# A change to a kernel

A Trainium2 kernel in raw Bass. Each change is traced through the code before it is run; then its result is given, and at the end why.

## The inputs

From the reference program:

~~~python
kernel_name = 'mk_prb_d1_jaxref_r4_e74d09'
~~~

The reference program's inputs, by name, type and shape:

~~~text
L0_attn_x: float32 [4, 2048, 256]
L0_attn_Wq: float32 [256, 256]
L0_attn_bq: float32 [256]
L0_attn_Wk: float32 [256, 256]
L0_attn_bk: float32 [256]
L0_attn_Wv: float32 [256, 256]
L0_attn_bv: float32 [256]
L0_attn_Wo: float32 [256, 256]
L0_attn_bo: float32 [256]
L0_ffn_k0: bool [512, 1024]
L0_ffn_k1: bool [1024, 1024]
L0_ffn_k2: bool [1024, 256]
L0_ffn_s0: float32 []
L0_ffn_s1: float32 []
L0_ffn_s2: float32 []
~~~

## The kernel

This version passes the check below. Parts that the changes do not touch are left out, as marked.

~~~python
from contextlib import ExitStack
import numpy as np
import concourse.bass as bass
from concourse import mybir
ALU = mybir.AluOpType
ACT = mybir.ActivationFunctionType
AX = mybir.AxisListType
F32 = mybir.dt.float32
F32R = mybir.dt.float32r
BF16 = mybir.dt.bfloat16
U8 = mybir.dt.uint8
I32 = mybir.dt.int32
P = 128
B, N, D, H = 4, 2048, 256, 16
DH = D // H
T = B * N
G = B * H
F = 1024
C = 512
NC = T // C
CB = N // C
TT = C // P
DT = D // P
FT = F // P
KT = N // P
PARTS = 2
AUG = 3 * DH
ROWS = AUG + PARTS
EPS = 1e-5
ADDED = 2
SCALE = 1.0 / float(np.sqrt(np.float32(D)))
SAFE = 40.0
THETA = 10000.0
HEADS = 4
PASSES = G // HEADS
STEPS = HEADS * KT
PBUF = 4
BANKS = 3
FFN_FROM = 2
PIECES = 4
ACT_TURN = 25
SPLIT_AT = 44
SUMS = 2 * FT
GROUPS = SUMS + TT
def turns(with_projection):
    tasks = [(n, m, 1.0) for n in range(FT) for m in range(2 * DT)]
    if with_projection:
        tasks += [(GROUPS + t, m, 2.0) for t in range(TT) for m in range(DT)]
    tasks += [(FT + n, m, 1.0) for n in range(FT) for m in range(2 * FT)]
    tasks += [(SUMS + t, m, 0.5) for t in range(TT) for m in range(2 * FT)]
    size = {n: max(m for k, m, _ in tasks if k == n) + 1 for n, _, _ in tasks}
    rate = sum(cost for _, _, cost in tasks) / STEPS
    by_step, ends, spent, at = [], [], 0.0, 0
    for s in range(STEPS + FFN_FROM):
        turn = []
        while at < len(tasks) and (spent < rate * (s + 1 - FFN_FROM) - 1e-6 or s == STEPS + FFN_FROM - 1):
            turn.append(tasks[at][:2])
            spent += tasks[at][2]
            at += 1
        by_step.append(turn)
        ends.append([n for n, m in turn if m == size[n] - 1])
    order = [n for end in ends for n in end]
    return by_step, ends, {n: k for k, n in enumerate(order)}
TURNS, ENDS, ORDER = zip(*(turns(p) for p in (False, True)))
def groups_before(i, projects):
    return (GROUPS + TT) * i - CB * TT if projects else GROUPS * i
def ahead(b, r, n):
    return (b, r + n) if r + n < CB else (b + 1, r + n - CB)
def exists(last_batch, r, n):
    return not last_batch or r + n < CB
def prepare(nc, a, w, scratch):
    ctx = ExitStack()
    with ctx:
        def sb(name, shape, dt):
            return ctx.enter_context(nc.sbuf_tensor(name, shape, dt))
        def sem(name):
            return ctx.enter_context(nc.semaphore(name))
# ... lines 78 to 111 left out
        size = sb("size", [P, 3], F32)
# ... lines 113 to 124 left out
        ps_t = ctx.enter_context(nc.psum_tensor("ps_t", [P, DT, C], F32))
        ps_p = ctx.enter_context(nc.psum_tensor("ps_p", [P, 2, C], F32))
        ps_v = ctx.enter_context(nc.psum_tensor("ps_v", [P, TT, D], F32))
        ps_n = ctx.enter_context(nc.psum_tensor("ps_n", [P, 2, C], F32))
# ... lines 129 to 178 left out
        def _(sp):
# ... lines 180 to 182 left out
            for n, name in enumerate(("bq", "bk")):
                sp.dma_start(bqk[:, n], a[name].rearrange("(m p) -> p m", p=P), allow_slow_non_contiguous=True).then_inc(weights_loaded, 16)
            sp.dma_start(per_head_f[:], a["per_head"]).then_inc(weights_loaded, 16)
            sp.dma_start(wv[:], a["Wv"].rearrange("(k p) n -> p k n", p=P)).then_inc(weights_loaded, 16)
# ... lines 187 to 200 left out
            with sp.Fori(0, B) as b:
                for r in range(CB):
# ... lines 203 to 205 left out
                    for j in range(4):
# ... lines 207 to 210 left out
                        sp.wait_ge(parts_ready, 16 * b + (4 * r + j + 3))
                        sp.dma_start((q_out if j < DT else k_out)[b, j % DT, r], parts[:, j % 2].bitcast(F32)).then_inc(parts_stored[j % 2], 16)
            sp.wait_ge(fill_ready, 2)
            sp.dma_start(scratch["shift"][0], fill[:].bitcast(F32)).then_inc(fill_stored, 16)
# ... lines 215 to 220 left out
        def _(act):
            for u in range(2):
                act.dma_start(x_chunk[:, u], x_c[0, u]).then_inc(chunk_loaded[u], 16)
            def deviation(n, u):
                act.wait_ge(var_ready, n + 1)
                nc.scalar.activation(std[:, u], var[:, u], ACT.Sqrt, bias=eps[:, 0:1], scale=1.0 / D).then_inc(std_ready, 1)
            def normalise(b, r):
                u = r % 2
                act.wait_ge(ln_ready, 4 * b + (r + 1))
                act.wait_ge(xn_used, 4 * b + (r + 1))
                for t in range(TT):
                    last = nc.scalar.activation(xn[:, u, t], x_chunk[:, u, t], ACT.Identity,
                                                bias=shift_ln[:, u, t:t + 1], scale=rstd[:, u, t:t + 1])
                last.then_inc(xn_ready, 1)
            def load_x(b, r, then):
                u = r % 2
                act.wait_ge(xn_ready, 4 * b + (r + 1))
                act.dma_start(x_chunk[:, u], x_c[then[0], then[1]]).then_inc(chunk_loaded[u], 16)
            def transposed(b, r):
                u = r % 2
                act.wait_ge(xn_used, 4 * b + (r + 3))
                act.wait_ge(xnT_stored[u], 32 * b + 16 * (r // 2 + 1))
                nc.scalar.activation(xnT[:, u].rearrange("p k n -> p (k n)"), ps_t[:].rearrange("p k n -> p (k n)"),
                                     ACT.Copy).then_inc(xnT_ready, 1)
# ... lines 245 to 291 left out
            def turn(b, r):
                u = r % 2
                pe.wait_ge(xn_ready, 4 * b + (r + 1))
                for t in range(TT):
                    for k in range(DT):
                        last = nc.tensor.transpose(ps_t[:, k, t * P:(t + 1) * P], xn[:, u, t, k * P:(k + 1) * P], ident[:])
                last.then_inc(xn_used, 1)
# ... lines 299 to 356 left out
        def _(dve):
            steps = [0]
            def done(ins, on=None):
                steps[0] += 1
                ins.then_inc(bound_step, 1)
                dve.wait_ge(bound_step, steps[0])
# ... lines 363 to 386 left out
            def factors(bb, rr):
                u, n = rr % 2, 4 * bb + rr
                dve.wait_ge(std_ready, n + 1)
                nc.vector.reciprocal(rstd[:, u], std[:, u]).then_inc(rstd_done, 1)
                dve.wait_ge(rstd_done, n + 1)
                nc.vector.scalar_tensor_tensor(out=shift_ln[:, u], in0=mean2[:, u], scalar=-0.5, in1=rstd[:, u],
                                               op0=ALU.mult, op1=ALU.mult).then_inc(ln_ready, 1)
# ... lines 394 to 397 left out
            def swap(b, n):
                dve.wait_ge(qk_ready, 16 * b + (n + 1))
                dve.wait_ge(turn_done, 16 * b + (n + 7))
                dve.sem_inc(swap_begun, 1)
                nc.vector.stream_shuffle(swapped[:, n % 2], qk[:, n % 8], [i ^ 1 for i in range(32)]).then_inc(swap_done, 1)
            def keep_norms(b, r):
                dve.wait_ge(norm_done, 4 * b + (r + 2))
                dve.wait_ge(norm_used, 4 * b + (r + 2))
                nc.vector.tensor_tensor(norms[:], norms[:], ps_n[:, r % 2], ALU.max).then_inc(norm_used, 1)
            def split(b, n):
                x, p = turned[:, n % 2], parts[:, n % 2]
                if n % 4 == ADDED:
                    dve.wait_ge(turn_done, 16 * b + (n + 8))
                    dve.wait_ge(turn_step, 32 * b + (2 * n + 2))
                    dve.wait_ge(parts_ready, 16 * b + (n + 1))
                    nc.vector.tensor_tensor(x, by_cos[:, n % 2], swapped[:, n % 2], ALU.add).then_inc(turn_done, 1)
                dve.wait_ge(turn_done, 16 * b + (n + 9))
                dve.wait_ge(parts_stored[n % 2], 128 * b + 16 * (n // 2 + 1))
                nc.vector.tensor_copy(p[:, 0], x).then_inc(split_step, 1)
                dve.wait_ge(split_step, 16 * b + (n + 1))
                nc.vector.tensor_tensor(p[:, 1], x, p[:, 0].bitcast(F32), ALU.subtract).then_inc(parts_ready, 1)
            def bound_scores():
                dve.wait_ge(worst_turned, 1)
                done(nc.vector.tensor_copy(worst_row[:], ps_t[0:1, 0, 0:P]))
                done(nc.vector.tensor_tensor(prod[:], worst_row[:, 0:P // 2], worst_row[:, P // 2:P], ALU.mult))
                nc.vector.tensor_reduce(bound2[:], prod[:], AX.X, ALU.max).then_inc(bound2_ready, 1)
                dve.wait_ge(bound2_ready, 1)
                nc.vector.tensor_scalar(w["loose"][:], bound2[:], (SAFE / SCALE) ** 2, 0.0, ALU.is_le, ALU.is_equal).then_inc(fill_ready, 1)
            def spread_bound():
                dve.wait_ge(bound_spread, 1)
                done(nc.vector.tensor_scalar(bcol[:], ps_t[0:G, 1, 0:1], -1.0, None, ALU.mult))
                nc.vector.tensor_scalar(fill[:], zero[:].bitcast(F32), bcol[:, 0:1], None, ALU.add).then_inc(fill_ready, 1)
            def batch(b, last_batch):
                for r in range(CB):
# ... lines 432 to 441 left out
                    if not another:
                        keep_norms(b, r)
                        dve.wait_ge(norm_used, NC + 2)
                        nc.vector.tensor_reduce(worst[:], norms[:], AX.X, ALU.max).then_inc(worst_ready, 1)
                        split(b, n + 2)
                        bound_scores()
# ... lines 448 to 461 left out
            dve.wait_ge(ffn_loaded, 16 * 6)
            nc.vector.tensor_tensor(d0[:], k0[:, 0:DT], k0[:, DT:2 * DT], ALU.subtract).then_inc(d0_ready, 1)
            done(nc.vector.tensor_scalar(sign2[:], s_in[:], 0.0, 2.0, ALU.is_ge, ALU.mult))
            done(nc.vector.tensor_scalar(sign[:], sign2[:], -1.0, None, ALU.add))
# ... lines 466 to 468 left out
            done(nc.vector.tensor_tensor(w["scale"][:], scale01[:], s_in[:, 2:3], ALU.mult))
            nc.vector.tensor_scalar(sign_n[:], sign[:], -1.0, None, ALU.mult).then_inc(signs_ready, 1)
            with dve.Fori(0, B - 1) as b:
                batch(b, False)
            batch(B - 1, True)
def maxima(nc, w, scratch):
    ctx = ExitStack()
    with ctx:
        def sb(name, shape, dt):
            return ctx.enter_context(nc.sbuf_tensor(name, shape, dt))
        def sem(name):
            return ctx.enter_context(nc.semaphore(name))
# ... lines 481 to 484 left out
        ps = ctx.enter_context(nc.psum_tensor("ps_max", [P, 2, N], F32))
# ... lines 486 to 494 left out
        def _(sp):
            loose = sp.value_load(w["loose"][0:1, 0:1], min_val=0, max_val=1)
            with sp.If(loose > 0):
                with sp.Fori(0, G) as g:
                    sp.wait_ge(scores_ready, KT * g + KT)
                    k_head, q_head = heads_of(scratch)
                    sp.dma_start(k_rows[0:2 * DH, :].bitcast(F32), k_head[g]).then_inc(rows_loaded, 16)
# ... lines 502 to 505 left out
                    for n in range(PARTS):
                        sp.dma_start(shift_out[g, n], parts[:, n].bitcast(F32), allow_slow_non_contiguous=True).then_inc(shift_stored, 16)
                sp.wait_ge(shift_stored, 16 * PARTS * (G + 1))
        @block.tensor
        def _(pe):
            loose = pe.value_load(w["loose"][0:1, 0:1], min_val=0, max_val=1)
            with pe.If(loose > 0):
                pe.sem_inc(scores_ready, KT)
                with pe.Fori(0, G) as g:
                    pe.wait_ge(rows_loaded, 16 * 4 * g + 16 * 4)
                    for t in range(KT):
                        pe.wait_ge(scores_used, KT * g + (t + 1))
                        for c in range(CB):
                            last = nc.tensor.matmul(ps[:, t % 2, c * C:(c + 1) * C], q_rows[:, t * P:(t + 1) * P],
                                                    k_rows[:, c * C:(c + 1) * C], start=True, stop=True)
                        last.then_inc(scores_ready, 1)
                pe.wait_ge(scores_used, KT * G + 2)
        @block.vector
        def _(dve):
            loose = dve.value_load(w["loose"][0:1, 0:1], min_val=0, max_val=1)
            with dve.If(loose > 0):
                dve.sem_inc(scores_used, 2)
                dve.sem_inc(shift_stored, 16 * PARTS)
                with dve.Fori(0, G) as g:
                    for t in range(KT):
                        dve.wait_ge(scores_ready, KT * g + (KT + t + 1))
                        nc.vector.tensor_reduce(least[:, t:t + 1], ps[:, t % 2], AX.X, ALU.max, negate=True).then_inc(scores_used, 1)
                    dve.wait_ge(scores_used, KT * g + (KT + 2))
                    dve.wait_ge(shift_stored, 16 * PARTS * g + 16 * PARTS)
                    nc.vector.tensor_copy(parts[:, 0], least[:]).then_inc(split_step, 1)
                    dve.wait_ge(split_step, g + 1)
                    nc.vector.tensor_tensor(parts[:, 1], least[:], parts[:, 0].bitcast(F32), ALU.subtract).then_inc(shift_ready, 1)
GROUP_ROWS = P // 2
LOADS = 2 * (2 + 4)
def heads_of(scratch):
    return (scratch[name].rearrange("a (g d) n -> g a d n", d=DH) for name in ("k", "q"))
def load_rows(sp, scratch, g, q_rows, k_rows, loaded):
    k_head, q_head = heads_of(scratch)
    shift = scratch["shift"].rearrange("a g (h w n) -> g w a h n", w=2, n=C)
    q_half = scratch["q"].rearrange("a (g d) (h w n) -> g a w d h n", d=DH, w=2, n=C)
    for w in range(2):
        at = GROUP_ROWS * w
        sp.dma_start(k_rows[at:at + 2 * DH, :].bitcast(F32), k_head[g]).then_inc(loaded, 16)
        sp.dma_start(k_rows[at + 2 * DH:at + AUG, :].bitcast(F32), k_head[g, 0]).then_inc(loaded, 16)
        sp.dma_start(q_rows[at:at + DH].bitcast(F32), q_half[g, 0, w]).then_inc(loaded, 16)
        sp.dma_start(q_rows[at + DH:at + 2 * DH].bitcast(F32), q_half[g, 0, w]).then_inc(loaded, 16)
        sp.dma_start(q_rows[at + 2 * DH:at + AUG].bitcast(F32), q_half[g, 1, w]).then_inc(loaded, 16)
        sp.dma_start(q_rows[at + AUG:at + ROWS].bitcast(F32), shift[g, w]).then_inc(loaded, 16)
def attend(nc, a, w, scratch, out):
    ctx = ExitStack()
    with ctx:
        def sb(name, shape, dt):
            return ctx.enter_context(nc.sbuf_tensor(name, shape, dt))
        def sem(name):
            return ctx.enter_context(nc.semaphore(name))
# ... lines 561 to 566 left out
        xT = sb("xT", [P, DT, C], F32)
        xT_hi = sb("xT_hi", [P, DT, C], F32R)
        xT_lo = sb("xT_lo", [P, DT, C], F32R)
        h1_hi = sb("h1_hi", [P, FT, C], F32R)
        h1_lo = sb("h1_lo", [P, FT, C], F32R)
        h2_hi = sb("h2_hi", [P, FT, C], F32R)
        h2_lo = sb("h2_lo", [P, FT, C], F32R)
        rest = sb("rest_sum", [P, TT, D], F32)
        bo = sb("bo", [P, D], F32)
        wo = sb("wo", [P, DT, D], F32)
        bv = sb("bv", [P, DT], F32)
        headsT = sb("headsT", [P, DT, C], F32)
        y = sb("y", [P, TT, D], F32)
        bv_wide = y[:, 0].rearrange("p (k n) -> p k n", k=DT)
        last_headsT = probs[:, :, 0:DT * C].rearrange("p r (k n) -> p r k n", k=DT)
        last_y = probs[:, :, DT * C:DT * C + TT * D].rearrange("p r (t d) -> p r t d", t=TT)
        ps_s = ctx.enter_context(nc.psum_tensor("ps_s", [P, 2, 2, C], F32))
        ps_o = ctx.enter_context(nc.psum_tensor("ps_o", [P, C], F32))
        ps_f = ctx.enter_context(nc.psum_tensor("ps_f", [P, BANKS, C], F32))
        rows_loaded = [sem(f"rows_loaded{u}") for u in range(2)]
# ... lines 587 to 590 left out
        y_loaded = sem("y_loaded")
# ... lines 592 to 603 left out
        sums_spread = sem("sums_spread")
        sums_inverted = sem("sums_inverted")
        heads_ready = sem("heads_ready")
        heads_stored = [sem(f"heads_stored{u}") for u in range(2)]
        xT_high = sem("xT_high")
        xT_split = sem("xT_split")
        group_done = sem("group_done")
        high_ready = sem("high_ready")
        group_used = sem("group_used")
        rest_ready = sem("rest_ready")
        rest_stored = sem("rest_stored")
        y_stored = sem("y_stored")
        last_done = sem("last_done")
        last_ready = sem("last_ready")
# ... lines 618 to 626 left out
        def _(sp):
            def load_head(g, u):
                load_rows(sp, scratch, g, q_rows[:, u], k_rows[:, u], rows_loaded[u])
            def load_v(g, u):
                sp.dma_start(v_ones[:, u, :, 0:DH], v_src[g]).then_inc(v_loaded[u], 16)
            def store_head(i, j):
                u = j % 2
                sp.wait_ge(heads_ready, HEADS * i + (j + 1))
                for c in range(CB):
                    sp.dma_start(out_rows[HEADS * i + j, :, c * C:(c + 1) * C], heads[32 * c:32 * c + DH, u]).then_inc(heads_stored[u], 16)
            def one_pass(b, r, last):
                i = CB * b + r
                projects = not (type(b) is int and b == 0)
                sp.wait_ge(rest_stored, 16 * i + 16)
                sp.sem_inc(turn_begun, 1)
                sp.dma_start(rest[:], x_src[b, r]).then_inc(x_loaded, 16)
                if projects:
                    for u in range(2):
                        sp.wait_ge(heads_stored[u], 2 * 16 * CB * CB * b + 16 * CB)
                        sp.sem_inc(turn_begun, 1)
                    sp.wait_ge(y_stored, 16 * i - 16 * (CB - 1))
                    sp.sem_inc(turn_begun, 1)
                    sp.dma_start(headsT[:], heads_src[b - 1, r]).then_inc(y_loaded, 16)
                    sp.dma_start(y[:], rest_out[b - 1, r]).then_inc(y_loaded, 16)
                for j in range(HEADS):
                    u = j % 2
                    if not last or j < 2:
                        sp.wait_ge(scores_ready, 2 * STEPS * i + 2 * KT * (j + 1))
                        load_head(HEADS * i + (j + 2), u)
                        sp.wait_ge(pv_done, STEPS * i + (KT * (j + 1) + PBUF))
                        sp.sem_inc(turn_begun, 1)
                        load_v(HEADS * i + (j + 2), u)
                    if j == 1 and not last:
                        sp.wait_ge(xT_split, i + 1)
                        sp.sem_inc(turn_begun, 1)
                        sp.dma_start(xT[:], xT_src[b, r + 1] if r < CB - 1 else xT_src[b + 1, 0]).then_inc(xT_loaded, 16)
                    if j == 2 and projects:
                        sp.wait_ge(group_used, groups_before(i, True) + (ORDER[True][GROUPS + TT - 1] + 1 + BANKS))
                        sp.sem_inc(turn_begun, 1)
                        sp.dma_start(y_out[b - 1, r], y[:]).then_inc(y_stored, 16)
                    if j >= 1:
                        store_head(i, j - 1)
                sp.wait_ge(group_used, groups_before(i, projects) + (len(ORDER[projects]) + BANKS))
                sp.sem_inc(turn_begun, 1)
                sp.dma_start(rest_out[b, r], rest[:]).then_inc(rest_stored, 16)
                store_head(i, HEADS - 1)
            sp.wait_ge(rows_set, 1)
            load_head(0, 0)
            sp.dma_start(bo[:], a["bo"].rearrange("(o n) -> o n", o=1).broadcast_to([P, D])).then_inc(consts_loaded, 16)
            sp.dma_start(bv[:], a["bv"].rearrange("(k p) -> p k", p=P), allow_slow_non_contiguous=True).then_inc(consts_loaded, 16)
            sp.dma_start(wo[:], a["Wo"].rearrange("(k p) n -> p k n", p=P)).then_inc(consts_loaded, 16)
            load_v(0, 0)
            sp.dma_start(xT[:], xT_src[0, 0]).then_inc(xT_loaded, 16)
            load_head(1, 1)
            load_v(1, 1)
# ... lines 682 to 690 left out
            for r in range(CB):
                one_pass(B - 1, r, r == CB - 1)
            sp.wait_ge(rest_stored, 16 * (PASSES + 1))
            for u in range(2):
                sp.wait_ge(heads_stored[u], 16 * CB * (G // 2 + 1))
# ... lines 696 to 703 left out
        def _(act):
            def exponentials(i, s):
                for half in range(2):
                    act.wait_ge(scores_ready, 2 * STEPS * i + (2 * s + half + 1))
                    if half == 0:
                        act.wait_ge(pv_done, STEPS * i + (s + 1))
                    nc.scalar.activation(probs[:, s % PBUF, half * 2 * C:(half + 1) * 2 * C],
                                         ps_s[:, half].rearrange("p c n -> p (c n)"), ACT.Exp, scale=SCALE).then_inc(probs_ready, 1)
            for s in range(ACT_TURN):
                exponentials(0, s)
# ... lines 714 to 719 left out
        def _(pe):
            def scores(i, s, half):
                j, t = s // KT, s % KT
                u = j % 2
                if t == 0 and half == 0:
                    pe.wait_ge(rows_loaded[u], 16 * LOADS * 2 * i + 16 * LOADS * (j // 2 + 1))
                pe.wait_ge(probs_ready, 2 * STEPS * i + (2 * s + half + 1))
                for w in range(2):
                    rows = slice(GROUP_ROWS * w, GROUP_ROWS * w + ROWS)
                    last = nc.tensor.matmul(ps_s[:, half, w], k_rows[rows, u, t * P:(t + 1) * P],
                                            q_rows[rows, u, half], start=True, stop=True)
                last.then_inc(scores_ready, 1)
            def weigh(i, s):
                j, t = s // KT, s % KT
                u = j % 2
                if t == 0 and s == 0:
                    pe.wait_ge(ones_set, 1)
                if t == 0:
                    pe.wait_ge(v_loaded[u], 32 * i + 16 * (j // 2 + 1))
                    pe.wait_ge(raw_ready, HEADS * i + (j + 2))
                pe.wait_ge(probs_ready, 2 * STEPS * i + (2 * s + 4))
                for c in range(CB):
                    last = nc.tensor.matmul(ps_o[32 * c:32 * c + 2 * DH], v_ones[:, u, t], probs[:, s % PBUF, c * C:(c + 1) * C],
                                            start=(t == 0), stop=(t == KT - 1))
                last.then_inc(pv_done, 1)
            def beside(i, projects, n, m):
                k_th = ORDER[projects][n]
                before = groups_before(i, projects)
                bank = k_th % BANKS
                if m == 0:
                    pe.wait_ge(group_used, before + (k_th + 2 if k_th < BANKS - 1 else k_th + 1))
                    if n == 0:
                        pe.wait_ge(xT_split, i + 1)
                    if n == FT or n == SUMS:
                        pe.wait_ge(group_used, before + (ORDER[projects][n - 2] + 1 + BANKS))
                    if n == GROUPS:
                        pe.wait_ge(y_loaded, 32 * i - 32 * (CB - 1))
                if m == 2 * (FT - 1) and (n == FT or n == SUMS):
                    pe.wait_ge(group_used, before + (ORDER[projects][n - 1] + 1 + BANKS))
                if n < FT:
                    k, x, wt = m // 2, (xT_hi, xT_lo)[m % 2], w["w0"]
                    to, lhs, rhs, size = ps_f[:, bank], wt[:, k, n * P:(n + 1) * P], x[:, k], 2 * DT
                elif n < SUMS:
                    k, x, wt = m // 2, (h1_hi, h1_lo)[m % 2], w["w1"]
                    to, lhs, rhs, size = ps_f[:, bank], wt[:, k, (n - FT) * P:(n - FT + 1) * P], x[:, k], 2 * FT
                elif n < GROUPS:
                    k, x, t = m // 2, (h2_hi, h2_lo)[m % 2], n - SUMS
                    to, lhs, rhs, size = ps_f[:, bank, 0:D], x[:, k, t * P:(t + 1) * P], w["w2"][:, k], 2 * FT
                else:
                    t = n - GROUPS
                    to, lhs, rhs, size = ps_f[:, bank, 0:D], headsT[:, m, t * P:(t + 1) * P], wo[:, m], DT
                last = nc.tensor.matmul(to, lhs, rhs, start=(m == 0), stop=(m == size - 1))
                if m == size - 1:
                    last.then_inc(group_done, 1)
            def one_pass(i, projects, last=False):
                for s in range(FFN_FROM, STEPS + FFN_FROM, 2):
                    ahead_of = s < STEPS or not last
                    if ahead_of:
                        scores(i, s, 0)
                        scores(i, s, 1)
                    for n, m in TURNS[projects][s]:
                        beside(i, projects, n, m)
                    if ahead_of:
                        scores(i, s + 1, 0)
                    for n, m in TURNS[projects][s + 1]:
                        beside(i, projects, n, m)
                    if ahead_of:
                        scores(i, s + 1, 1)
                    weigh(i, s - 2)
                    weigh(i, s - 1)
            pe.sem_inc(pv_done, PBUF)
            for s in range(FFN_FROM):
                for half in range(2):
                    scores(0, s, half)
            pe.wait_ge(consts_loaded, 48)
            pe.wait_ge(bv_spread, 1)
            for k in range(DT):
                last = nc.tensor.matmul(ps_f[:, 0, 0:D], bv_wide[:, k], wo[:, k], start=(k == 0), stop=(k == DT - 1))
            last.then_inc(bias_made, 1)
            with pe.Fori(0, CB) as i:
                one_pass(i, False)
            with pe.Fori(CB, PASSES - 1) as i:
                one_pass(i, True)
            one_pass(PASSES - 1, True, last=True)
            pe.wait_ge(group_used, groups_before(PASSES, True) + BANKS)
            pe.wait_ge(raw_ready, G + 2)
            for r in range(CB):
                pe.wait_ge(last_loaded[r], 32)
                for t in range(TT):
                    if r > 0:
                        pe.wait_ge(last_ready, TT * (r - 1) + t + 1)
# ... lines 811 to 815 left out
        def _(pool):
# ... lines 817 to 819 left out
            def one_pass(i):
                for j in range(HEADS):
                    u = j % 2
                    if j == 0:
                        pool.wait_ge(x_loaded, 16 * i + 16)
                        for t in range(TT):
                            add = nc.gpsimd.tensor_tensor(rest[:, t], rest[:, t], bo[:], ALU.add)
                        add.then_inc(rest_ready, 1)
                    pool.wait_ge(sums_inverted, PIECES * HEADS * i + PIECES * (j + 1))
                    nc.gpsimd.tensor_tensor(heads[:, u], heads[:, u], sums[:, u], ALU.mult).then_inc(heads_ready, 1)
            with pool.Fori(0, PASSES) as i:
                one_pass(i)
        @block.vector
        def _(dve):
            def finish(i, j):
                u = j % 2
                dve.wait_ge(heads_stored[u], 32 * CB * i + 16 * CB * (j // 2 + 1))
                dve.wait_ge(pv_done, STEPS * i + (KT * (j + 1) + PBUF))
                nc.vector.tensor_copy(heads[:, u], ps_o[:]).then_inc(raw_ready, 1)
                dve.wait_ge(raw_ready, HEADS * i + (j + 3))
                dve.sem_inc(tail_begun, 1)
                nc.vector.stream_shuffle(sums[:, u], heads[:, u], [DH] * 32).then_inc(sums_spread, 1)
            def invert(i, j, piece):
                at = sums[:, j % 2, piece * (C // PIECES):(piece + 1) * (C // PIECES)]
                dve.wait_ge(sums_spread, HEADS * i + (j + 1))
                nc.vector.reciprocal(at, at).then_inc(sums_inverted, 1)
            def take(i, projects, n):
                k_th = ORDER[projects][n]
                bank = k_th % BANKS
                dve.wait_ge(group_done, groups_before(i, projects) + (k_th + 1))
                if n < SUMS:
                    hi, lo = ((h1_hi, h1_lo), (h2_hi, h2_lo))[n // FT]
                    hi, lo = hi[:, n % FT], lo[:, n % FT]
                    nc.vector.tensor_scalar(hi, ps_f[:, bank], 0.0, None, ALU.max).then_inc(high_ready, 1)
                    dve.wait_ge(high_ready, SUMS * i + (n + 1))
                    nc.vector.scalar_tensor_tensor(out=lo, in0=ps_f[:, bank], scalar=0.0, in1=hi.bitcast(F32),
                                                   op0=ALU.max, op1=ALU.subtract).then_inc(group_used, 1)
                elif n < GROUPS:
                    t = n - SUMS
                    if t == 0:
                        dve.wait_ge(rest_ready, i + 1)
                    nc.vector.scalar_tensor_tensor(out=rest[:, t], in0=ps_f[:, bank, 0:D], scalar=w["scale"][:, 0:1], in1=rest[:, t],
                                                   op0=ALU.mult, op1=ALU.add).then_inc(group_used, 1)
                else:
                    t = n - GROUPS
                    if t == 0:
                        dve.wait_ge(y_loaded, 32 * i - 32 * (CB - 1))
                    nc.vector.tensor_tensor(y[:, t], ps_f[:, bank, 0:D], y[:, t], ALU.add).then_inc(group_used, 1)
            def split(i):
                dve.wait_ge(xT_loaded, 16 * i + 16)
                nc.vector.tensor_copy(xT_hi[:], xT[:]).then_inc(xT_high, 1)
                dve.wait_ge(xT_high, i + 1)
                nc.vector.tensor_tensor(xT_lo[:], xT[:], xT_hi[:].bitcast(F32), ALU.subtract).then_inc(xT_split, 1)
            def one_pass(i, projects, last=False):
                for s in range(FFN_FROM, STEPS + FFN_FROM, 2):
                    for n in ENDS[projects][s] + ENDS[projects][s + 1]:
                        take(i, projects, n)
                    if s % KT == 0:
                        finish(i, s // KT - 1)
                    if s > KT and s % KT // 2 in range(1, PIECES + 1):
                        invert(i, s // KT - 1, s % KT // 2 - 1)
                    if s == SPLIT_AT and not last:
                        split(i + 1)
                for piece in range(PIECES):
                    invert(i, HEADS - 1, piece)
            nc.vector.memset(k_rows[:].bitcast(F32), 1.0).then_inc(rows_set, 1)
            dve.sem_inc(raw_ready, 2)
            dve.wait_ge(consts_loaded, 48)
# ... lines 888 to 891 left out
            dve.wait_ge(bias_made, 1)
            nc.vector.tensor_tensor(bo[:], bo[:], ps_f[:, 0, 0:D], ALU.add).then_inc(bias_ready, 1)
            dve.wait_ge(bias_ready, 1)
            dve.sem_inc(group_used, BANKS)
# ... lines 896 to 900 left out
            for r in range(CB):
                for t in range(TT):
                    bank = (ps_f[:, t] if t < BANKS else ps_o)[:, 0:D]
                    dve.wait_ge(last_done, TT * r + t + 1)
                    nc.vector.tensor_tensor(last_y[:, r, t], bank, last_y[:, r, t], ALU.add).then_inc(last_ready, 1)
def layer(nc, a, out):
    def dram(name, shape, dt):
        return nc.dram_tensor(name, shape, dt, kind="Internal").ap()
# ... lines 909 to 917 left out
    with ExitStack() as ctx:
        w = {
            "w0": ctx.enter_context(nc.sbuf_tensor("ffn_w0", [P, DT, F], F32R)),
            "w1": ctx.enter_context(nc.sbuf_tensor("ffn_w1", [P, FT, F], F32R)),
            "w2": ctx.enter_context(nc.sbuf_tensor("ffn_w2", [P, FT, D], F32R)),
            "scale": ctx.enter_context(nc.sbuf_tensor("ffn_scale", [P, 1], F32)),
            "loose": ctx.enter_context(nc.sbuf_tensor("loose", [1, 1], I32)),
# ... lines 925 to 928 left out
def tables():
    inv = np.float32(1.0) / np.float32(THETA) ** (np.arange(0, DH, 2, dtype=np.float32) / np.float32(DH))
    angle = np.arange(N, dtype=np.float32)[None, :] * np.repeat(inv.astype(np.float32), 2)[:, None]
    sign = np.where(np.arange(DH) % 2 == 0, np.float32(-1), np.float32(1))[:, None]
    cos = np.tile(np.cos(angle), (P // DH, 1)).astype(np.float32)
    sin = np.tile(np.sin(angle) * sign, (P // DH, 1)).astype(np.float32)
    same = (np.arange(P)[:, None] // DH == np.arange(32)[None, :] // (32 * DH // P)).astype(np.float32)
    return {"cos": cos, "sin": sin, "ident": np.eye(P, dtype=np.float32), "per_head": same}
INPUTS = {"x": "L0_attn_x", "Wq": "L0_attn_Wq", "bq": "L0_attn_bq", "Wk": "L0_attn_Wk", "bk": "L0_attn_bk", "Wv": "L0_attn_Wv",
          "bv": "L0_attn_bv", "Wo": "L0_attn_Wo", "bo": "L0_attn_bo", "k0": "L0_ffn_k0", "k1": "L0_ffn_k1", "k2": "L0_ffn_k2",
          "s0": "L0_ffn_s0", "s1": "L0_ffn_s1", "s2": "L0_ffn_s2"}
def kernel(**inputs):
# ... lines 941 to 951 left out
    for name, x in arrays.items():
        args[name[3:]] = nc.dram_tensor(name, x.shape, mybir.dt.from_np(x.dtype), kind="ExternalInput").ap()
    out = nc.dram_tensor("out_y", (B, N, D), F32, kind="ExternalOutput").ap()
# ... lines 955 to 958 left out
~~~

## The check

Each version is built for the chip and then run in the instruction-level simulator with its race detector on. The run must end, and the outputs must be finite and agree with the reference within bounds. A version can fail by a data race, a semaphore race, a deadlock, NaN or inf, wrong values, a read of memory that it has not written, or a refusal by the build. The simulator fills memory that was never written with NaN and refuses most reads of bytes that still belong to an earlier tile.

## Change 1, to the kernel above

~~~diff
--- before.py
+++ after.py
@@ -41,29 +41,52 @@
 ACT_TURN = 25
 SPLIT_AT = 44
 SUMS = 2 * FT
-GROUPS = SUMS + TT
-def turns(with_projection):
-    tasks = [(n, m, 1.0) for n in range(FT) for m in range(2 * DT)]
-    if with_projection:
-        tasks += [(GROUPS + t, m, 2.0) for t in range(TT) for m in range(DT)]
-    tasks += [(FT + n, m, 1.0) for n in range(FT) for m in range(2 * FT)]
-    tasks += [(SUMS + t, m, 0.5) for t in range(TT) for m in range(2 * FT)]
-    size = {n: max(m for k, m, _ in tasks if k == n) + 1 for n, _, _ in tasks}
-    rate = sum(cost for _, _, cost in tasks) / STEPS
-    by_step, ends, spent, at = [], [], 0.0, 0
-    for s in range(STEPS + FFN_FROM):
-        turn = []
-        while at < len(tasks) and (spent < rate * (s + 1 - FFN_FROM) - 1e-6 or s == STEPS + FFN_FROM - 1):
-            turn.append(tasks[at][:2])
-            spent += tasks[at][2]
-            at += 1
-        by_step.append(turn)
-        ends.append([n for n, m in turn if m == size[n] - 1])
-    order = [n for end in ends for n in end]
-    return by_step, ends, {n: k for k, n in enumerate(order)}
-TURNS, ENDS, ORDER = zip(*(turns(p) for p in (False, True)))
-def groups_before(i, projects):
-    return (GROUPS + TT) * i - CB * TT if projects else GROUPS * i
+FIRST, SECOND, THIRD = range(3)
+PROJECT_AT = 2 * 4
+ROUNDS = [(KT * j + t, n) for j in range(HEADS) for t, n in
+          [(3 * k + m, m + 1) for k in range(KT // 3) for m in range(2)] + [(KT - 1, 1)]]
+def sums_in(layer):
+    return (FT, FT, TT)[layer]
+def size_of(layer):
+    return (2 * DT, 2 * FT, 2 * FT)[layer]
+def spread(total, weights):
+    ends = [round(total * sum(weights[:n + 1]) / sum(weights)) for n in range(len(weights))]
+    return [e - b for b, e in zip([0] + ends, ends)]
+def visits():
+    weights = ([3, 4, 2] * (KT // 3) + [3]) * HEADS
+    counts = [[1, 2] * (FT // 2), [5] * 6 + [6] * 2, [3, 2, 3, 2]]
+    out, at = [], 0
+    for layer in (FIRST, SECOND, THIRD):
+        for phase, n in enumerate(counts[layer]):
+            share = [1, 0][:n] if layer == FIRST else weights[at:at + n]
+            part = 0
+            for count in spread(size_of(layer), share):
+                out.append([(layer, phase, part + m) for m in range(count)])
+                part += count
+            at += n
+    assert len(out) == len(weights)
+    return out
+def rounds():
+    left, out, ends = visits(), [], []
+    for at, (first, count) in enumerate(ROUNDS):
+        n = 3 if count == 2 else 1 if first % KT == KT - 1 else 0
+        out.append(left[:n])
+        ends.append([(layer, phase) for visit in left[:n] for layer, phase, part in visit if part == size_of(layer) - 1])
+        left = left[n:]
+    assert not left
+    return out, ends
+VISITS, ENDS = rounds()
+def place(projects, layer, phase):
+    if layer == FIRST:
+        return phase
+    return (FT + 1) * layer + phase + (TT if projects else 0)
+PROJECT_PLACE = FT + 1
+OUTS = (place(False, THIRD, TT) + 1, place(True, THIRD, TT) + 1)
+def swap_number(layer, phase):
+    return (FT - 1) * layer + phase
+SWAPS = swap_number(THIRD, TT - 1)
+def outs_before(i, projects):
+    return OUTS[True] * i - CB * TT if projects else OUTS[False] * i
 def ahead(b, r, n):
     return (b, r + n) if r + n < CB else (b + 1, r + n - CB)
 def exists(last_batch, r, n):
@@ -577,6 +600,7 @@
         bv = sb("bv", [P, DT], F32)
         headsT = sb("headsT", [P, DT, C], F32)
         y = sb("y", [P, TT, D], F32)
+        carry = (xT[:, 0], headsT[:, 0])
         bv_wide = y[:, 0].rearrange("p (k n) -> p k n", k=DT)
         last_headsT = probs[:, :, 0:DT * C].rearrange("p r (k n) -> p r k n", k=DT)
         last_y = probs[:, :, DT * C:DT * C + TT * D].rearrange("p r (t d) -> p r t d", t=TT)
@@ -607,7 +631,9 @@
         heads_stored = [sem(f"heads_stored{u}") for u in range(2)]
         xT_high = sem("xT_high")
         xT_split = sem("xT_split")
+        half_done = sem("half_done")
         group_done = sem("group_done")
+        carry_added = sem("carry_added")
         high_ready = sem("high_ready")
         group_used = sem("group_used")
         rest_ready = sem("rest_ready")
@@ -658,15 +684,16 @@
                         load_v(HEADS * i + (j + 2), u)
                     if j == 1 and not last:
                         sp.wait_ge(xT_split, i + 1)
+                        sp.wait_ge(group_used, outs_before(i, projects) + place(projects, FIRST, FT) + 1 + BANKS)
                         sp.sem_inc(turn_begun, 1)
                         sp.dma_start(xT[:], xT_src[b, r + 1] if r < CB - 1 else xT_src[b + 1, 0]).then_inc(xT_loaded, 16)
                     if j == 2 and projects:
-                        sp.wait_ge(group_used, groups_before(i, True) + (ORDER[True][GROUPS + TT - 1] + 1 + BANKS))
+                        sp.wait_ge(group_used, outs_before(i, True) + PROJECT_PLACE + TT + BANKS)
                         sp.sem_inc(turn_begun, 1)
                         sp.dma_start(y_out[b - 1, r], y[:]).then_inc(y_stored, 16)
                     if j >= 1:
                         store_head(i, j - 1)
-                sp.wait_ge(group_used, groups_before(i, projects) + (len(ORDER[projects]) + BANKS))
+                sp.wait_ge(group_used, outs_before(i, projects) + OUTS[projects] + BANKS)
                 sp.sem_inc(turn_begun, 1)
                 sp.dma_start(rest_out[b, r], rest[:]).then_inc(rest_stored, 16)
                 store_head(i, HEADS - 1)
@@ -742,55 +769,65 @@
                     last = nc.tensor.matmul(ps_o[32 * c:32 * c + 2 * DH], v_ones[:, u, t], probs[:, s % PBUF, c * C:(c + 1) * C],
                                             start=(t == 0), stop=(t == KT - 1))
                 last.then_inc(pv_done, 1)
-            def beside(i, projects, n, m):
-                k_th = ORDER[projects][n]
-                before = groups_before(i, projects)
-                bank = k_th % BANKS
-                if m == 0:
-                    pe.wait_ge(group_used, before + (k_th + 2 if k_th < BANKS - 1 else k_th + 1))
-                    if n == 0:
+            def out_used(i, projects, at):
+                pe.wait_ge(group_used, outs_before(i, projects) + max(at + 1, BANKS))
+            def beside(i, projects, layer, phase, part):
+                at = place(projects, layer, phase)
+                size = size_of(layer)
+                if part == 0:
+                    out_used(i, projects, at + 1)
+                    if layer == FIRST and phase == 0:
                         pe.wait_ge(xT_split, i + 1)
-                    if n == FT or n == SUMS:
-                        pe.wait_ge(group_used, before + (ORDER[projects][n - 2] + 1 + BANKS))
-                    if n == GROUPS:
-                        pe.wait_ge(y_loaded, 32 * i - 32 * (CB - 1))
-                if m == 2 * (FT - 1) and (n == FT or n == SUMS):
-                    pe.wait_ge(group_used, before + (ORDER[projects][n - 1] + 1 + BANKS))
-                if n < FT:
-                    k, x, wt = m // 2, (xT_hi, xT_lo)[m % 2], w["w0"]
-                    to, lhs, rhs, size = ps_f[:, bank], wt[:, k, n * P:(n + 1) * P], x[:, k], 2 * DT
-                elif n < SUMS:
-                    k, x, wt = m // 2, (h1_hi, h1_lo)[m % 2], w["w1"]
-                    to, lhs, rhs, size = ps_f[:, bank], wt[:, k, (n - FT) * P:(n - FT + 1) * P], x[:, k], 2 * FT
-                elif n < GROUPS:
-                    k, x, t = m // 2, (h2_hi, h2_lo)[m % 2], n - SUMS
-                    to, lhs, rhs, size = ps_f[:, bank, 0:D], x[:, k, t * P:(t + 1) * P], w["w2"][:, k], 2 * FT
-                else:
-                    t = n - GROUPS
-                    to, lhs, rhs, size = ps_f[:, bank, 0:D], headsT[:, m, t * P:(t + 1) * P], wo[:, m], DT
-                last = nc.tensor.matmul(to, lhs, rhs, start=(m == 0), stop=(m == size - 1))
-                if m == size - 1:
+                    if phase > 0:
+                        pe.wait_ge(half_done, SWAPS * i + swap_number(layer, phase))
+                if phase == 0 and layer > FIRST and part in (0, 2 * (FT - 2)):
+                    pe.wait_ge(group_used, outs_before(i, projects) + place(projects, layer - 1, FT if part else FT - 2) + 1 + BANKS)
+                k, low = part // 2, part % 2
+                for half in range(2):
+                    n = phase if half == 0 else (phase - 1) % sums_in(layer)
+                    rows = slice(GROUP_ROWS * half, GROUP_ROWS * (half + 1))
+                    bank = ps_f[:, (at + 1 - half) % BANKS]
+                    if layer == FIRST:
+                        to, lhs, rhs = bank, w0[rows, k, n * P:(n + 1) * P], (xT_hi, xT_lo)[low][rows, k]
+                    elif layer == SECOND:
+                        to, lhs, rhs = bank, w1[rows, k, n * P:(n + 1) * P], (h1_hi, h1_lo)[low][rows, k]
+                    else:
+                        to, lhs, rhs = bank[:, 0:D], (h2_hi, h2_lo)[low][rows, k, n * P:(n + 1) * P], w2[rows, k]
+                    begins = part == 0 and (half == 0 or phase == 0)
+                    ends = part == size - 1 and (half == 1 or phase == sums_in(layer) - 1)
+                    last = nc.tensor.matmul(to, lhs, rhs, start=begins, stop=ends)
+                    if ends:
+                        last.then_inc(group_done, 1)
+                    elif part == size - 1:
+                        last.then_inc(half_done, 1)
+            def project(i):
+                pe.wait_ge(y_loaded, 32 * i - 32 * (CB - 1))
+                for t in range(TT):
+                    at = PROJECT_PLACE + t
+                    out_used(i, True, at)
+                    for k in range(DT):
+                        last = nc.tensor.matmul(ps_f[:, at % BANKS, 0:D], headsT[:, k, t * P:(t + 1) * P], wo[:, k],
+                                                start=(k == 0), stop=(k == DT - 1))
                     last.then_inc(group_done, 1)
             def one_pass(i, projects, last=False):
-                for s in range(FFN_FROM, STEPS + FFN_FROM, 2):
-                    ahead_of = s < STEPS or not last
-                    if ahead_of:
-                        scores(i, s, 0)
-                        scores(i, s, 1)
-                    for n, m in TURNS[projects][s]:
-                        beside(i, projects, n, m)
-                    if ahead_of:
-                        scores(i, s + 1, 0)
-                    for n, m in TURNS[projects][s + 1]:
-                        beside(i, projects, n, m)
-                    if ahead_of:
-                        scores(i, s + 1, 1)
-                    weigh(i, s - 2)
-                    weigh(i, s - 1)
+                for n, (first, count) in enumerate(ROUNDS):
+                    for m in range(2 * count):
+                        ahead_by = first + FFN_FROM + m // 2
+                        if ahead_by < STEPS or not last:
+                            scores(i, ahead_by, m % 2)
+                        visit = m if count == 2 else m - 1
+                        if 0 <= visit < len(VISITS[n]):
+                            for layer, phase, part in VISITS[n][visit]:
+                                beside(i, projects, layer, phase, part)
+                    if projects and n == PROJECT_AT:
+                        project(i)
+                    for m in range(count):
+                        weigh(i, first + m)
+            w0, w1, w2 = w["w0"], w["w1"], w["w2"]
             pe.sem_inc(pv_done, PBUF)
             for s in range(FFN_FROM):
-                for half in range(2):
-                    scores(0, s, half)
+                scores(0, s, 0)
+                scores(0, s, 1)
             pe.wait_ge(consts_loaded, 48)
             pe.wait_ge(bv_spread, 1)
             for k in range(DT):
@@ -801,7 +838,7 @@
             with pe.Fori(CB, PASSES - 1) as i:
                 one_pass(i, True)
             one_pass(PASSES - 1, True, last=True)
-            pe.wait_ge(group_used, groups_before(PASSES, True) + BANKS)
+            pe.wait_ge(group_used, outs_before(PASSES, True) + BANKS)
             pe.wait_ge(raw_ready, G + 2)
             for r in range(CB):
                 pe.wait_ge(last_loaded[r], 32)
@@ -843,42 +880,67 @@
                 at = sums[:, j % 2, piece * (C // PIECES):(piece + 1) * (C // PIECES)]
                 dve.wait_ge(sums_spread, HEADS * i + (j + 1))
                 nc.vector.reciprocal(at, at).then_inc(sums_inverted, 1)
-            def take(i, projects, n):
-                k_th = ORDER[projects][n]
-                bank = k_th % BANKS
-                dve.wait_ge(group_done, groups_before(i, projects) + (k_th + 1))
-                if n < SUMS:
-                    hi, lo = ((h1_hi, h1_lo), (h2_hi, h2_lo))[n // FT]
-                    hi, lo = hi[:, n % FT], lo[:, n % FT]
-                    nc.vector.tensor_scalar(hi, ps_f[:, bank], 0.0, None, ALU.max).then_inc(high_ready, 1)
-                    dve.wait_ge(high_ready, SUMS * i + (n + 1))
-                    nc.vector.scalar_tensor_tensor(out=lo, in0=ps_f[:, bank], scalar=0.0, in1=hi.bitcast(F32),
-                                                   op0=ALU.max, op1=ALU.subtract).then_inc(group_used, 1)
-                elif n < GROUPS:
-                    t = n - SUMS
-                    if t == 0:
-                        dve.wait_ge(rest_ready, i + 1)
-                    nc.vector.scalar_tensor_tensor(out=rest[:, t], in0=ps_f[:, bank, 0:D], scalar=w["scale"][:, 0:1], in1=rest[:, t],
-                                                   op0=ALU.mult, op1=ALU.add).then_inc(group_used, 1)
+            def keep(i, projects, layer):
+                bank = ps_f[:, place(projects, layer, 0) % BANKS]
+                dve.wait_ge(group_done, outs_before(i, projects) + place(projects, layer, 0) + 1)
+                if layer == THIRD:
+                    dve.wait_ge(rest_ready, i + 1)
+                    add_rest(bank, TT - 1).then_inc(group_used, 1)
                 else:
-                    t = n - GROUPS
-                    if t == 0:
-                        dve.wait_ge(y_loaded, 32 * i - 32 * (CB - 1))
-                    nc.vector.tensor_tensor(y[:, t], ps_f[:, bank, 0:D], y[:, t], ALU.add).then_inc(group_used, 1)
+                    nc.vector.tensor_copy(carry[layer], bank).then_inc(group_used, 1)
+            def add_rest(bank, t):
+                return nc.vector.scalar_tensor_tensor(out=rest[:, t], in0=bank[:, 0:D], scalar=w["scale"][:, 0:1], in1=rest[:, t],
+                                                      op0=ALU.mult, op1=ALU.add)
+            def take(i, projects, layer, n):
+                final = n >= sums_in(layer) - 2
+                at = place(projects, layer, n + 1)
+                bank = ps_f[:, at % BANKS]
+                dve.wait_ge(group_done, outs_before(i, projects) + (place(projects, layer, sums_in(layer)) if final else at) + 1)
+                if layer == THIRD:
+                    if n == TT - 1:
+                        dve.wait_ge(group_used, outs_before(i, projects) + place(projects, layer, 0) + 1 + BANKS)
+                    add_rest(bank, n).then_inc(group_used, 1)
+                    return
+                if n == FT - 1:
+                    dve.wait_ge(group_used, outs_before(i, projects) + place(projects, layer, 0) + 1 + BANKS)
+                    nc.vector.tensor_tensor(carry[layer], bank, carry[layer], ALU.add).then_inc(carry_added, 1)
+                    dve.wait_ge(carry_added, 2 * i + layer + 1)
+                    bank = carry[layer]
+                hi, lo = ((h1_hi, h1_lo), (h2_hi, h2_lo))[layer]
+                hi, lo = hi[:, n], lo[:, n]
+                nc.vector.tensor_scalar(hi, bank, 0.0, None, ALU.max).then_inc(high_ready, 1)
+                dve.wait_ge(high_ready, SUMS * i + (FT * layer + n + 1))
+                nc.vector.scalar_tensor_tensor(out=lo, in0=bank, scalar=0.0, in1=hi.bitcast(F32),
+                                               op0=ALU.max, op1=ALU.subtract).then_inc(group_used, 1)
+            def take_projected(i):
+                dve.wait_ge(y_loaded, 32 * i - 32 * (CB - 1))
+                for t in range(TT):
+                    at = PROJECT_PLACE + t
+                    dve.wait_ge(group_done, outs_before(i, True) + at + 1)
+                    nc.vector.tensor_tensor(y[:, t], ps_f[:, at % BANKS, 0:D], y[:, t], ALU.add).then_inc(group_used, 1)
             def split(i):
                 dve.wait_ge(xT_loaded, 16 * i + 16)
                 nc.vector.tensor_copy(xT_hi[:], xT[:]).then_inc(xT_high, 1)
                 dve.wait_ge(xT_high, i + 1)
                 nc.vector.tensor_tensor(xT_lo[:], xT[:], xT_hi[:].bitcast(F32), ALU.subtract).then_inc(xT_split, 1)
             def one_pass(i, projects, last=False):
-                for s in range(FFN_FROM, STEPS + FFN_FROM, 2):
-                    for n in ENDS[projects][s] + ENDS[projects][s + 1]:
-                        take(i, projects, n)
-                    if s % KT == 0:
-                        finish(i, s // KT - 1)
-                    if s > KT and s % KT // 2 in range(1, PIECES + 1):
-                        invert(i, s // KT - 1, s % KT // 2 - 1)
-                    if s == SPLIT_AT and not last:
+                for n, (first, count) in enumerate(ROUNDS):
+                    j, ended = first // KT, first + count
+                    if ended % KT == 0:
+                        finish(i, j)
+                    for layer, phase in ENDS[n]:
+                        if phase == 0:
+                            keep(i, projects, layer)
+                        else:
+                            take(i, projects, layer, phase - 1)
+                        if phase == sums_in(layer) - 1:
+                            take(i, projects, layer, phase)
+                    if projects and n == PROJECT_AT:
+                        take_projected(i)
+                    piece = n % (len(ROUNDS) // HEADS)
+                    if j > 0 and piece < PIECES:
+                        invert(i, j - 1, piece)
+                    if first <= SPLIT_AT < ended and not last:
                         split(i + 1)
                 for piece in range(PIECES):
                     invert(i, HEADS - 1, piece)
~~~

### Trace

1. Hunks in order.
 - Constants: TURNS/ORDER replaced by ROUNDS, VISITS, ENDS, `place`, OUTS, `swap_number`, `outs_before`.
 - `carry = (xT[:, 0], headsT[:, 0])`: scratch inside existing buffers.
 - Semaphores half_done and carry_added added.
 - SP: extra group_used wait before the xT reload; thresholds renumbered for the y and rest stores.
 - PE: `beside` splits each contraction into two 64-row halves, the two of one phase on different ps_f banks; `project` and a new `one_pass`.
 - PE tail threshold renumbered.
 - DVE: `keep`, new `take`, `take_projected`, new `one_pass`.

2. Schedule counts. KT=16, so each head has rounds (0,1),(1,2),(3,1),(4,2),...,(13,2),(15,1): 11 rounds, 44 per pass. Visits per head are 5*3+1=16, hence 64. Counts give FIRST 12, SECOND 30+12=42, THIRD 10: 64, equal to len(weights). FIRST with share [1,0] puts all 4 parts in the first visit and leaves an empty second one. Both asserts hold. In one-visit rounds `visit = m - 1` gives -1, 0: one call. Every score s from 2 to 65 is issued once and every weigh 0 to 63 once.

3. Group numbering. A layer yields sums+1 groups: phase 0 half 1 (the second half of the last sum, alone), then half 1 of phase p completing sum p-1, then half 0 of the last phase. Places are FIRST 0..8, SECOND 9..17, THIRD 18..22; with projection 9..12 are projections, then 13..21 and 22..26. OUTS = 23 and 27. `outs_before(4, True)` = 108-16 = 92 = 4*23, and the final value is 432-16 = 416 = 92+12*27. Consistent.

4. Do the halves accumulate correctly? Sum 0: phase 0, half 0 starts bank (0+1)%3=1 with start=True; phase 1, half 1 has n=0, bank 1%3=1, start=False, and ends. Sum 7: half 1 in phase 0 goes alone to bank 0; half 0 in phase 7 goes to bank 8%3=2 with start and stop. They are added through carry. The two open groups lie in different banks, so one `first_mm` does not clear the other's bits.

5. Could two row tiles write one bank at once? The Trainium skill's PSUM page warns that different row tiles may not access one bank at the same time. Within a phase the halves use banks at+1 and at. A sum moves from row tile 0 to row tile 64 at the next phase, after `pe.wait_ge(half_done, SWAPS * i + swap_number(layer, phase))`. Increments per pass are 7+7+3=17=SWAPS; before SECOND phase 1 the wait is 17i+8, which counts FIRST's seven and SECOND phase 0. It closes for phase changes; layer changes are tested next.

6. Bank reuse. `out_used(at+1)` waits group_used ≥ before+max(at+2,3), with 3 as the base.
 - FIRST phase 0: threshold 3, all of the previous pass evacuated, needed because 23%3 is not 0.
 - FIRST phase 2 takes bank 0 for place 3: threshold 4, place 0 evacuated.
 - SECOND phase 0 (no projection): banks 0 and 1, threshold 11, places 0..7 evacuated; prior users 6 and 7 are among them.
 - With projection, places 13 and 14: threshold 15, places 0..11 evacuated; prior users 10 and 11.
 - THIRD phase 3, place 22: threshold 23, so 20 groups evacuated, 0..19; prior user 19.
 Evacuated implies finished, so row tiles across layers are ordered too. DVE evacuates in place order: keep 0, take(p-1) at place p, then the last two.

7. Does the last phase signal out of order? Half 0 is issued first, so place 8 increments group_done before place 7 does. `final` makes both takes wait for `place(projects, layer, sums_in(layer)) + 1`, that is 9, so both are finished. take(5) waits 7 only, which place 6 supplies.

8. Operands of later layers. SECOND phase 0 part 0 waits place 6, sum 5, and parts 0..11 read k 0..5. Part 12 waits place 8, all sums, and parts 12..15 read k=6,7. The same form serves THIRD, and with projection `place(projects, FIRST, ...)` stays 6 and 8 because FIRST ignores TT. Rewriting h1 in the next pass follows a group_done counted after every SECOND matmul.

9. carry[0] = xT[:, 0]. Is xT still needed? The keep in pass i waits group_done; PE produced that group after `pe.wait_ge(xT_split, i + 1)`, so both split reads are finished. The next xT load waits for place 8+1+BANKS, so every read of carry has ended. split(i+1) waits xT_loaded, so xT_hi/xT_lo are not overwritten under FIRST either. Closed.

10. carry[1] = headsT[:, 0]. In projecting passes PE reads headsT in `project` at round 8, before SECOND starts (FIRST's twelve visits end in round 7). The SECOND keep waits group_done 14, beyond the projections' 10..13. The next headsT load follows `rest_stored` of the previous pass, stored after `OUTS[projects] + BANKS`. Early passes do not load headsT. Printed lines show no other user; some setup lines are left out.

11. DVE read-after-write. keep increments group_used, and the FT-1 take waits place(layer,0)+1+BANKS before reading carry. The in-place add increments carry_added, waited as 2i+layer+1, two per pass. high_ready is waited as 16i+8*layer+n+1 in order. For THIRD, keep updates rest[:,3] and take(3) waits on it. In `lo`, both SBUF inputs start at partition 0, so the quadrant warning does not apply.

12. Could DVE and PE block each other? In rounds 10, 21, 32, 43 DVE runs `finish` first, waiting for weighs at the end of that PE round. PE has one visit there, so a group ending in the visit is not awaited inside it. Round 10 is visit 15, SECOND phase 0; even part 12 needs only place 8, taken in DVE round 7. Round 21 ends phase 3 and round 32 ends phase 6, taken after finish, with PE proceeding to the weighs. In round 8 `project` at 12 needs place 9 evacuated, which `take_projected` supplies with nothing blocking before it.

13. Score and probability loop: scores(first+3) needs exp(first+2), which needs pv_done for weigh first-2, issued in an earlier round. SP stores head 0 after head 1's weighs and the FIRST wait, before finish(i,2) needs it. split(i+1) falls in round (44,1), head 2, after SP's j==1 load can issue. No cycle appears.

14. Operand legality: lhs and rhs both use rows 0:64 or 64:128, matching row tiles at 0 and 64; each output is one bank, 512 or 256 fp32. Closures w0, w1, w2 are bound before `one_pass` is called. Growth is two semaphores; the total cannot be formed, since lines are left out.

15. Weighing: no fault found. The riskiest new access is the second row tile writing the first's bank, closed by the half_done wait and by `out_used`; next is carry inside xT, closed by the added SP group_used wait. The forecast is a pass, with residual risk in left-out lines and the detector.

Verdict before the run: it passes the check (chance of passing: 85 in 100).

### Result

The version passed the check. It also gave the right result on a Trainium2 chip.

## Why change 1 passed

A near version deadlocked:

~~~text
DeadlockException: Deadlock detected!
simulate(): machine quiescent with 7 timeline(s) still parked — deadlock:
  The program has branches, so an instruction said to be still to come may never run.
  Core 0: PE is stuck at I-9635 (EventSemaphore, just before kernel.py:757): rows_loaded0 (Sem153) is 6144 and must be >= 6336. Everything found on this core that adds to it has run; SP I-4174 (DMACopy, kernel.py:577) is the last in program order.
  Core 0: ACT is stuck at I-10548 (EventSemaphore, just after kernel.py:738): barrier_Pool_Activation_PE_DVE_SP_release (Sem97) is 0 and must be >= 1. PL I-10557 (EventSemaphore) would add 4, but comes 6 instructions after I-9772, where PL is stuck.
[cut]
~~~

From that version to this one:

~~~diff
--- before.py
+++ after.py
@@ -42,5 +42,4 @@
 SPLIT_AT = 44
 SUMS = 2 * FT
-GROUPS = SUMS + TT
 FIRST, SECOND, THIRD = range(3)
 PROJECT_AT = 2 * 4
@@ -813,8 +812,8 @@
             def one_pass(i, projects, last=False):
                 for n, (first, count) in enumerate(ROUNDS):
-                    more = first + FFN_FROM < STEPS or not last
                     for m in range(2 * count):
-                        if more:
-                            scores(i, first + FFN_FROM + m // 2, m % 2)
+                        ahead_by = first + FFN_FROM + m // 2
+                        if ahead_by < STEPS or not last:
+                            scores(i, ahead_by, m % 2)
                         visit = m if count == 2 else m - 1
                         if 0 <= visit < len(VISITS[n]):
~~~

The easiest place to break is the end of the last pass, where PE's look-ahead of `FFN_FROM` steps runs past the last head. `ROUNDS` now mixes one and two steps, and the round starting at 61 looks ahead to steps 63 and 64. Step 63 must be issued; step 64 belongs to a head that does not exist.

The passing code decides per step: `ahead_by = first + FFN_FROM + m // 2`, then `if ahead_by < STEPS or not last:`. The near version decided once per round with `more = first + FFN_FROM < STEPS or not last`; 63 < 64 also admitted step 64.

There j = 4 and u = 0, so in pass 15 `scores` waits for 384 * 15 + 192 * 3 = 6336, the value in the message at I-9635. SP loads 32 even heads at 192 each, 6144, and under `if not last or j < 2:` loads no more; I-4174 is the last adder and everything that adds has run. PE stays parked. The message gives the stuck wait; the rule, that no wait may ask for a load never issued, follows from the code.

In the new PSUM split, the half_done wait and `out_used` order the row tiles. The Trainium skill's PSUM page requires that order between row tiles on one bank.

The trace in hindsight. Steps 3 to 9 carried the forecast: group numbers, bank reuse, row-tile order and the carry buffers recount correctly.

Step 2 is false: "Every score s from 2 to 65 is issued once". That holds for the first fifteen passes; the last issues 2 to 63 and must skip 64 and 65. So `ahead_by < STEPS or not last` was never examined, and step 13's "No cycle appears" was reached without testing that tail, where the near version hung.

Step 10 leaves other users of the carry buffers to left-out setup lines, and step 14 leaves the semaphore total open. The simulator pass settles both for this build; the separate chip run gave the right result.

To carry over. When a change regroups a look-ahead loop into rounds of unequal length, test the end guard for each step of the last pass and compare the semaphore value it waits for with the loads actually issued.
